# A change to a kernel

A Trainium2 kernel in Tile. Each change is traced through the code before it is run; then its result is given, and at the end why.

## The inputs

From the reference program:

~~~python
kernel_name = 'mk_conv_seq_d2_conv_nchw384_70bf76'
~~~

The reference program's inputs, by name, type and shape:

~~~text
x: float32 [8, 384, 32, 32]
L0_conv_w_qkv: float32 [1152, 384]
L0_conv_b_qkv: float32 [1152]
L0_conv_w_proj: float32 [384, 384]
L0_conv_b_proj: float32 [384]
L0_conv_g1: float32 [384]
L0_conv_beta1: float32 [384]
L0_conv_g2: float32 [384]
L0_conv_beta2: float32 [384]
L0_conv_w_fc1: float32 [1536, 384]
L0_conv_b_fc1: float32 [1536]
L0_conv_w_fc2: float32 [384, 1536]
L0_conv_b_fc2: float32 [384]
L1_conv_dw_w: float32 [384, 1, 7, 7]
L1_conv_dw_b: float32 [384]
L1_conv_ln_w: float32 [384]
L1_conv_ln_b: float32 [384]
L1_conv_w1: float32 [384, 1536]
L1_conv_b1: float32 [1536]
L1_conv_grn_gamma: float32 [1536]
L1_conv_grn_beta: float32 [1536]
L1_conv_w2: float32 [1536, 384]
L1_conv_b2: float32 [384]
~~~

## The kernel

This version passes the check below. Parts that the changes do not touch are left out, as marked.

~~~python
import heapq
from contextlib import ExitStack
import concourse.bass as bass
import concourse.tile as tile
from concourse import mybir
from concourse._compat import with_exitstack
from concourse.masks import make_identity
F32 = mybir.dt.float32
AF = mybir.ActivationFunctionType
ALU = mybir.AluOpType
AX = mybir.AxisListType
P = 128
B, C, H, W = 8, 384, 32, 32
N = H * W
CT = C // P
HEADS, HD = 8, 48
NP = HEADS // 2
HID = 4 * C
HT = HID // P
KS, PAD = 7, 3
HP, WP = H + 2 * PAD, W + 2 * PAD
NH = N // 2
KT = N // P
VW = HD + 1
CM = 2
NC = HT // CM
U = 0.857
SCALE = HD ** -0.5
EPS0, EPS1, GRN_EPS = 1e-5, 1e-6, 1e-6
SUM_LOW, SUM_HIGH = 1e-25, 1e25
FORMS = (
# ... lines 32 to 47 left out
ORDER = (0, NP - 1, 1, 2)
DENSE = []
# ... lines 50 to 52 left out
_WIDTHS = [
# ... lines 54 to 61 left out
NVEC = _n
class Flow:
    def __init__(self):
        self.now, self.n, self.due, self.inside = 0.0, 0, [], False
    def pe(self, us):
        self.now += us
        if self.inside:
            return
        self.inside = True
        while self.due and self.due[0][0] <= self.now:
            at, _, chain, paced = heapq.heappop(self.due)
            self._step(chain, at, paced)
        self.inside = False
    def _step(self, chain, at, paced):
        wait = next(chain, None)
        if wait is not None:
            self.n += 1
            heapq.heappush(self.due, ((at if paced else self.now) + wait, self.n, chain, paced))
    def spawn(self, chain, paced=False):
        self._step(chain, self.now, paced)
        return chain
    def finish(self, chain):
        if chain is None:
            return
        self.due = [d for d in self.due if d[2] is not chain]
        heapq.heapify(self.due)
        inside, self.inside = self.inside, True
        for _ in chain:
            pass
        self.inside = inside
# ... lines 92 to 105 left out
):
    nc = tc.nc
    PSUM = bass.MemoryType.PSUM
    const = ctx.enter_context(tc.tile_pool(name="const", bufs=1))
    one = ctx.enter_context(tc.tile_pool(name="one", bufs=1))
    two = ctx.enter_context(tc.tile_pool(name="two", bufs=2))
    three = ctx.enter_context(tc.tile_pool(name="three", bufs=3))
    ring = ctx.enter_context(tc.tile_pool(name="ring", bufs=9))
    small = ctx.enter_context(tc.tile_pool(name="small", bufs=4))
    dram = ctx.enter_context(tc.tile_pool(name="dram", bufs=4, space=bass.MemoryType.DRAM))
    ps_s = ctx.enter_context(tc.tile_pool(name="ps_s", bufs=2, space=PSUM))
    ps_o = ctx.enter_context(tc.tile_pool(name="ps_o", bufs=4, space=PSUM))
    flow = Flow()
    s_fc2 = dram.tile([P, len(FORMS), 4 * P], F32, tag="s_fc2", bufs=1, name="s_fc2")
    s_w2 = dram.tile([P, len(FORMS), 4 * P], F32, tag="s_w2", bufs=1, name="s_w2")
    s_w1 = dram.tile([P, HT // 2, 4, P], F32, tag="s_w1", bufs=1, name="s_w1")
    def half(h):
        return slice(h * NH, (h + 1) * NH)
    def image_of(t, b):
        return t[b] if isinstance(b, int) else t[bass.ds(b, 1)].rearrange("o c n -> (o c) n")
    def load_x(b, tag):
        xt = one.tile([P, CT, N], F32, tag=tag, name=f"{tag}_{b}")
        src = image_of(x, b).rearrange("(c p) n -> p c n", p=P)
        for h in range(2):
            nc.sync.dma_start(out=xt[:, :, half(h)], in_=src[:, :, half(h)])
        return xt
    vec = const.tile([P, NVEC], F32, name="vec")
    wqkv = const.tile([P, 3 * CT * C], F32, name="wqkv")
    wqk_sb = wqkv[:, : 2 * CT * C].rearrange("p (c m o) -> p c m o", c=CT, o=P)
    wv_sb = wqkv[:, 2 * CT * C :].rearrange("p (c o) -> p c o", c=CT)
    wproj_sb = const.tile([P, CT, C], F32, name="wproj_sb")
    ident = const.tile([P, P], F32, name="ident")
    ones = const.tile([P, P], F32, name="ones")
    eps0 = const.tile([P, 1], F32, name="eps0")
    eps1 = const.tile([P, 1], F32, name="eps1")
    pad = const.tile([P, CT, HP, WP], F32, name="pad")
    v = const.tile([P, KT, HEADS * VW + 64 - VW], F32, name="v")
    attn = const.tile([P, NP, NH], F32, name="attn")
    low = const.tile([P, 1], F32, name="low")
    high = const.tile([P, 1], F32, name="high")
    bqk = const.tile([P, 2 * CT], F32, name="bqk")
    bv = const.tile([P, NP], F32, name="bv")
    bout = const.tile([P, CT], F32, name="bout")
    bfc1 = const.tile([P, HT], F32, name="bfc1_f")
    b1 = const.tile([P, HT], F32, name="b1_f")
    b2 = const.tile([P, CT], F32, name="b2_f")
    def col(name, i):
        at, width = VEC[name]
        assert i < width
        return vec[:, at + i : at + i + 1]
    def inner(ct):
        return pad[:, ct, PAD : PAD + H, PAD : PAD + W]
    def image(ap):
        return ap.rearrange("p (h w) -> p h w", h=H)
    def o_tile(name):
        return ps_o.tile([P, NH], F32, tag="o", name=name)
    def weighted(dst, part, name, k):
        if k == 0:
            nc.vector.tensor_scalar(dst, part, col(name, 0), None, ALU.mult)
        else:
            nc.vector.scalar_tensor_tensor(dst, part, col(name, k), dst, ALU.mult, ALU.add)
    def column_sums(ps, i, weights, rows=slice(0, P)):
        nc.tensor.matmul(out=ps[rows, i : i + 1], lhsT=weights, rhs=ones[:, 0:1], start=True, stop=True)
        flow.pe(0.2)
    def columns(name):
        at, width = VEC[name]
        return vec[:, at : at + width]
    class Weights:
        def __init__(self, plan, held=None):
            self.todo = list(plan)
            self.tiles = {}
            self.held, self.owed = held, 0
            for _ in range(9):
                self.load()
        def release(self):
            self.held = None
            owed, self.owed = self.owed, 0
            for _ in range(owed):
                self.load()
        def load(self):
            if self.todo and self.todo[0][0][0] == self.held:
                self.owed += 1
            elif self.todo:
                key, source = self.todo.pop(0)
                t = ring.tile([P, 6 * P], F32, tag="w", name="_".join(str(k) for k in key))
                if source is not None:
                    nc.sync.dma_start(out=t[:, : source.shape[1]], in_=source)
                self.tiles[key] = t.rearrange("p (k o) -> p k o", o=P)
        def at(self, *key):
            return self.tiles[key]
        def used(self, *key):
            del self.tiles[key]
            self.load()
    def chunk(w, c):
        return w[:, c * 6 * P : (c + 1) * 6 * P]
    RAW = ("A11", "A12", "A21", "A22", "A31", "A32")
    def plan_fc1(tag):
        return [((f"fc1_{tag}", c), chunk(wfc1, c)) for c in range(NC)]
    def plan_fc2(tag):
        return [((f"fc2_{tag}", a), chunk(wfc2, c)) for c, a in enumerate(RAW)]
    def block_of(w, m, k):
        at = ((m - 1) * HT + 4 * (k - 1)) * P
        return w[:, at : at + 4 * P]
    def plan_thirds(name, w, sums):
        plan = []
        for i, form in enumerate(FORMS):
            plain = form[0] == "a"
            plan.append(((name, i), block_of(w, int(form[1]), int(form[2])) if plain else sums[:, i, :]))
        return plan
    def plan_fc2_fast(tag):
        return plan_thirds(f"fc2_{tag}", wfc2, s_fc2)
    def plan_w1(tag, fast=True):
        plan = []
        for i in range(NC):
            plan.append(((f"w1_{tag}", i, "A"), chunk(w1, i)))
            if fast:
                plan.append(((f"w1_{tag}", i, "S"), s_w1[:, i, :, :].rearrange("p j o -> p (j o)")))
        return plan
    def plan_w2(tag, fast=True):
        if fast:
            return plan_thirds(f"w2_{tag}", w2, s_w2)
        return [((f"w2_{tag}", a), chunk(w2, c)) for c, a in enumerate(RAW)]
    def linear(lhsT, rhs, nk, name):
        ps = ps_s.tile([P, N], F32, tag="s", name=name)
        for k in range(nk):
            for h in range(2):
                nc.tensor.matmul(
                    out=ps[:, half(h)],
                    lhsT=lhsT(k),
# ... lines 235 to 237 left out
                )
            flow.pe(2 * U)
        return ps
    def linear_half(lhsT, rhs, nk, h, name):
        ps = o_tile(name)
        for k in range(nk):
            nc.tensor.matmul(out=ps, lhsT=lhsT(k), rhs=rhs(k)[:, half(h)], start=(k == 0), stop=(k == nk - 1))
            flow.pe(U)
        return ps
    def accumulate(bank, pairs):
        for k, (lhsT, rhs) in enumerate(pairs):
            nc.tensor.matmul(out=bank, lhsT=lhsT, rhs=rhs, start=k == 0, stop=k == len(pairs) - 1)
            flow.pe(U)
    table = [None]
    def ln_table():
        if table[0] != "ln":
            nc.scalar.preload_act_table_set("natural_log_exp_and_others")
        table[0] = "ln"
    def other_table(dst, src, function, **kw):
        nc.scalar.activation(dst, src, function, **kw)
        table[0] = None
    def layernorm(src, dst, h, eps, g, name, switch, spare=False, spaced=False, slow=1.0):
        cols = h if isinstance(h, slice) else half(h)
        if isinstance(h, slice):
            h = h.start
        width = cols.stop - cols.start
        if spare:
            a, *squares = (attn[:, i, :width] for i in range(4))
            rstd = a
        else:
            a = one.tile([P, NH], F32, tag="ln_a", name=f"{name}_a{h}")[:, :width]
        nc.vector.tensor_tensor(a, src[:, 0, cols], src[:, 1, cols], ALU.add)
        nc.vector.tensor_tensor(a, a, src[:, 2, cols], ALU.add)
        yield 2.6 * slow
        total = o_tile(f"{name}_sum{h}")[:, :width]
        nc.tensor.matmul(out=total, lhsT=ones, rhs=a, start=True, stop=True)
        flow.pe(U * width / NH)
        yield 0.8
        for ct in range(CT):
            nc.vector.scalar_tensor_tensor(dst[:, ct, cols], total, -1.0 / C, src[:, ct, cols], ALU.mult, ALU.add)
        yield 0.8 * slow
        if not spare:
            squares = [three.tile([P, NH], F32, tag="ln_sq", name=f"{name}_sq{h}_{ct}")[:, :width] for ct in range(CT)]
        for ct in range(CT):
            nc.scalar.activation(squares[ct], dst[:, ct, cols], AF.Square)
            if spaced:
                yield 1.7
        yield 0.8 if spaced else 1.8 * slow
        nc.vector.tensor_tensor(squares[0], squares[0], squares[1], ALU.add)
        nc.vector.tensor_tensor(squares[0], squares[0], squares[2], ALU.add)
        yield 1.8 * slow
        var = o_tile(f"{name}_var{h}")[:, :width]
        nc.tensor.matmul(out=var, lhsT=ones, rhs=squares[0], start=True, stop=True)
        flow.pe(U * width / NH)
        yield 0.8
        if not spare:
            rstd = one.tile([P, NH], F32, tag="ln_rstd", name=f"{name}_rstd{h}")[:, :width]
        if switch:
            ln_table()
        nc.scalar.activation(rstd, var, AF.Ln, bias=eps, scale=1.0 / C)
        nc.scalar.activation(rstd, rstd, AF.Exp, scale=-0.5)
        yield (2.6 if switch else 1.2) * slow
        for ct in range(CT):
            nc.vector.scalar_tensor_tensor(dst[:, ct, cols], dst[:, ct, cols], col(g, ct), rstd, ALU.mult, ALU.mult)
    def abreast(*args, parts=(0, 1)):
        chains = [layernorm(*args[:2], h, *args[2:], spare=(h is parts[1])) for h in parts]
        while chains:
            waits = []
            for chain in list(chains):
                wait = next(chain, None)
                if wait is None:
                    chains.remove(chain)
                else:
                    waits.append(wait)
            if waits:
                yield 1.4 * max(waits)
    def both(*args, slow=1.0):
        for h in range(2):
            yield from layernorm(*args[:2], h, *args[2:], slow=slow)
    def pieces(at):
        for i in range(2 * CT):
            own = 16 * i + (16 if i >= CT else 0)
            other = 64 * (i % 2) + HD
            yield at(NP - 1)[own : own + 16], at(i // 2)[other : other + 16]
    def qk(b, xn):
        big = one.tile([P, HT * N], F32, tag="big", name=f"qk_{b}")
        parts = big[:, : 2 * NP * N].rearrange("p (i m n) -> p i m n", i=2, m=NP)
        for m in range(CT):
            for i in range(2):
                at = i * CT + m
                def evict(dst, ps):
                    nc.scalar.activation(dst, ps, AF.Identity, bias=bqk[:, at : at + 1], scale=1.0 if i else SCALE)
                args = lambda k: wqk_sb[:, k, at, :], lambda k: xn[:, k, :], CT
                if (m, i) != (CT - 1, 1):
                    evict(parts[:, i, m, :], linear(*args, f"qk_{b}_{at}"))
        moves = [(own, other) for i in range(2) for own, other in pieces(lambda m: parts[:, i, m, :])]
        for own, other in moves[:-2]:
            nc.sync.dma_start(out=own, in_=other)
        def last_tile():
            for h in range(2):
                evict(parts[:, 1, CT - 1, half(h)], linear_half(*args, h, f"qk_{b}_last_{h}"))
            for own, other in moves[-2:]:
                nc.sync.dma_start(out=own, in_=other)
        return parts[:, 0], parts[:, 1], last_tile
    def heads(t):
        return v[:, t, : HEADS * VW].rearrange("p (h w) -> p h w", w=VW)
    def values(b, xn):
        for t in range(KT):
            ps = o_tile(f"v_{b}_{t}")
            for k in range(CT):
                nc.tensor.matmul(
                    out=ps[:, :C],
                    lhsT=xn[:, k, t * P : (t + 1) * P],
# ... lines 351 to 353 left out
                )
            flow.pe(3 * U * C / NH)
            nc.scalar.copy(heads(t)[:, :, :HD], ps[:, :C].rearrange("p (h d) -> p h d", h=HEADS))
    def proj(b, xt, qh):
        for ct in range(CT):
            ps = o_tile(f"proj_{b}_{qh}_{ct}")
            for m in range(CT):
                nc.tensor.matmul(
                    out=ps,
                    lhsT=wproj_sb[:, m, ct * P : (ct + 1) * P],
                    rhs=attn[:, m, :],
                    start=(m == 0),
                    stop=(m == CT - 1),
                )
            flow.pe(CT * U)
            nc.vector.scalar_tensor_tensor(
                xt[:, ct, half(qh)], ps, bout[:, ct : ct + 1], xt[:, ct, half(qh)], ALU.add, ALU.add
            )
    def average(b, qh, m, outs, sums, backs):
        tag = f"{b}_{qh}_{m}"
        nc.scalar.copy(attn[:, m, :], outs[0])
        yield 0.6
        nc.vector.tensor_tensor(attn[:, m, :], outs[1], attn[:, m, :], ALU.add)
        at = (qh * NP + m) * 8
        part = sums[:, at : at + 8]
        rows = attn[HD : HD + 65 : 64, m, :]
        nc.sync.dma_start(out=part, in_=rows.rearrange("j (a e) -> j a e", e=8))
        yield 2.8
        inv = small.tile([P, 8], F32, tag="inv", name=f"inv_{tag}")
        nc.vector.reciprocal(inv, part)
        back = backs[m] = dram.tile([2, NH], F32, tag=f"back{m}", name=f"back_{tag}")
# ... lines 385 to 387 left out
        while NP - 1 not in backs:
            yield 1.0
        for i, (own, other) in enumerate(pieces(lambda k: attn[:, k, :])):
            if i // 2 == m:
                nc.sync.dma_start(out=other, in_=own)
        yield 2.0
        r = two.tile([P, NH], F32, tag="r", name=f"r_{tag}")
# ... lines 395 to 400 left out
        yield 2.4
        nc.vector.tensor_tensor(attn[:, m, :], attn[:, m, :], r, ALU.mult)
    def attention(b, xt, qT, kT, last_tile, xn, first=None):
        sums = two.tile([P, 2 * NP * 8], F32, tag="sums", name=f"sums_{b}")
        outs, chains, ps, backs = {}, {}, {}, ({}, {})
        def scores(qh, m, t):
            s = ps_s.tile([P, 2, NH], F32, tag="s", name=f"s_{b}_{qh}_{m}_{t}")
            for j in range(2):
                for i in range(2):
                    k0 = t * P + 64 * i
                    nc.tensor.matmul(
                        out=s[64 * i : 64 * i + 64, j, :],
                        lhsT=kT[64 * j : 64 * j + HD, m, k0 : k0 + 64],
# ... lines 414 to 416 left out
                    )
            flow.pe(U)
            p = three.tile([P, 2, NH], F32, tag="p", name=f"p_{b}_{qh}_{m}_{t}")
            nc.scalar.activation(p, s, AF.Exp)
            return p
        def product(qh, m, t, p):
            if t == 0:
                for i in range(2):
                    outs[i] = o_tile(f"o_{b}_{qh}_{m}_{i}")
            for i in range(2):
                keys = slice(64 * i, 64 * i + 64)
                for j in range(2):
                    at = (2 * m + j) * VW
                    nc.tensor.matmul(
                        out=outs[i][64 * j : 64 * j + 64, :],
                        lhsT=v[keys, t, at : at + 64],
                        rhs=p[keys, j, :],
                        start=(t == 0),
                        stop=(t == KT - 1),
                    )
            flow.pe(U)
            if t == KT - 1:
                chains[qh, m] = flow.spawn(average(b, qh, m, dict(outs), sums, backs[qh]))
        steps = [(qh, m, t) for qh in range(2) for m in ORDER for t in range(KT)]
        ln_table()
        ln = None
        for n in range(len(steps) + 2):
            if n == 2:
                last_tile()
            if n < len(steps):
                ps[n] = scores(*steps[n])
            if n >= 2:
                product(*steps[n - 2], ps.pop(n - 2))
            if n - 2 == len(steps) // 2 + 6:
                flow.finish(first)
                for m in (NP - 1, *range(CT)):
                    flow.finish(chains[0, m])
                proj(b, xt, 0)
                ln = flow.spawn(layernorm(xt, xn, 0, eps0, "g2", f"ln2_{b}", False, spaced=True))
        def rest():
            for m in (NP - 1, *range(CT)):
                flow.finish(chains[1, m])
            for seen, op in ((low, ALU.min), (high, ALU.max)):
                ext = small.tile([P, 1], F32, tag="ext", name=f"ext_{b}_{op.name}")
                nc.vector.tensor_reduce(ext, sums, AX.X, op)
                nc.vector.tensor_tensor(seen, seen, ext, op)
            proj(b, xt, 1)
        return ln, rest
    def exact_attention(xt, qT, kT):
        nc.vector.memset(attn, 0.0)
        for qt in range(N // P):
            for m in range(NP):
                for j in range(2):
                    q0 = qt * P
                    head = 2 * m + j
                    rows = slice(64 * j, 64 * j + HD)
                    tag = f"{qt}_{head}"
                    s = ps_s.tile([P, N], F32, tag="s", name=f"xs_{tag}")
                    for h in range(2):
                        nc.tensor.matmul(
                            out=s[:, half(h)], lhsT=qT[rows, m, q0 : q0 + P], rhs=kT[rows, m, half(h)], start=True, stop=True
                        )
                    nmax = small.tile([P, 1], F32, tag="nmax", name=f"xnmax_{tag}")
                    nc.vector.tensor_reduce(nmax, s, AX.X, ALU.max, negate=True)
                    p = three.tile([P, N], F32, tag="p", name=f"xp_{tag}")
                    rsum = small.tile([P, 1], F32, tag="rsum", name=f"xrsum_{tag}")
                    nc.scalar.activation(p, s, AF.Exp, bias=nmax, accum_out=rsum)
                    nc.vector.reciprocal(rsum, rsum)
                    nc.vector.tensor_scalar(p, p, rsum, None, ALU.mult)
                    pT = three.tile([P, KT, P], F32, tag="p", name=f"xpT_{tag}")
                    for g in range(2):
                        ps = ps_o.tile([P, 4, P], F32, tag="o", name=f"xt_{tag}_{g}")
                        for i in range(4):
                            t = 4 * g + i
                            nc.tensor.transpose(ps[:, i, :], p[:, t * P : (t + 1) * P], ident)
                        nc.scalar.copy(pT[:, 4 * g : 4 * g + 4, :], ps)
                    o = o_tile(f"xo_{tag}")
                    orow = slice(64 * j, 64 * j + HD)
                    for t in range(KT):
                        nc.tensor.matmul(
                            out=o[orow, :P],
                            lhsT=v[:, t, head * VW : head * VW + HD],
# ... lines 499 to 501 left out
                        )
                    nc.vector.tensor_copy(attn[orow, m, q0 % NH : q0 % NH + P], o[orow, :P])
            if (qt + 1) * P % NH == 0:
                for own, other in pieces(lambda k: attn[:, k, :]):
                    nc.sync.dma_start(out=other, in_=own)
                proj("x", xt, qt * P // NH)
    def gelu_half(hid, m, h, xn, weights, wname, name):
        w = weights.at(wname, m // CM)[:, m % CM * CT : (m % CM + 1) * CT, :]
        ps = linear_half(lambda k: w[:, k, :], lambda k: xn[:, k, :], CT, h, f"{name}_{h}_{m}")
        other_table(hid[:, m, half(h)], ps, AF.Gelu, bias=bfc1[:, m : m + 1])
    def difference(dst, more, less):
        nc.scalar.mul(dst, less, -1.0)
        nc.gpsimd.dma_start(out=dst, in_=more, accum_op=ALU.add)
    def pad_half(xt, r, n):
        rows = slice(n * H // 2, (n + 1) * H // 2)
        nc.scalar.copy(inner(r)[:, rows, :], xt[:, r, half(n)].rearrange("p (h w) -> p h w", w=W))
    def add_first(xt, r, n, bank):
        dst = xt[:, r, half(n)]
        nc.vector.scalar_tensor_tensor(dst, bank, col("bfc2", r), dst, ALU.add, ALU.add)
    def mlp(b, xt, xn, weights, tag, ln, rest, before_fc2):
        hid = one.tile([P, HT * N], F32, tag="big", name=f"hid_{b}").rearrange("p (m n) -> p m n", m=HT)
        e = [three.tile([P, 2, NH], F32, tag="p", name=f"fc2_e_{b}_{i}") for i in range(2)]
        wa = f"fc1_{tag}"
        flow.finish(ln)
        for m in range(HT):
            gelu_half(hid, m, 0, xn, weights, wa, f"fc1_{b}")
            if m == 3 and rest:
                rest()
                ln = flow.spawn(layernorm(xt, xn, 1, eps0, "g2", f"ln2_{b}", True))
        flow.finish(ln)
        for m in range(HT):
            gelu_half(hid, m, 1, xn, weights, wa, f"fc1_{b}")
# ... lines 534 to 540 left out
        bias = lambda r: col("bfc2", r)
        by_thirds(xt, hid, e, True, weights, f"fc2_{tag}", bias, lambda r, n: pad_half(xt, r, n), f"fc2_{b}")
    def by_thirds(xt, hid, e, made, weights, wname, column, done, name):
# ... lines 544 to 547 left out
        spare = three.tile([P, 2, NH], F32, tag="p", name=f"{name}_spare")
        count = iter(range(len(FORMS)))
        def product(pairs):
            n = next(count)
            if n % 2:
                bank = ps_s.tile([P, 2, NH], F32, tag="s", name=f"{name}_p{n}")[:, 0, :]
            else:
                bank = o_tile(f"{name}_p{n}")
            w = weights.at(wname, n)
            accumulate(bank, [(w[:, k, :], pairs[k // 2][:, k % 2, :]) for k in range(4)])
            weights.used(wname, n)
            return bank
        def copy(dst, bank):
            nc.scalar.copy(dst, bank)
            return dst
        def temporary(key):
            return two.tile([P, NH], F32, tag="r", name=f"{name}_{key}")
        def bias(r, dst, part):
            nc.vector.scalar_tensor_tensor(dst, part, column(r), dst, ALU.add, ALU.add)
        def op(dst, x, y, which=ALU.add):
            nc.vector.tensor_tensor(dst, x, y, which)
        def both_pairs(dst, x, y, which=ALU.add):
            for i in range(2):
                op(dst[i], x[i], y[i], which)
                yield 1.6
        def adding(dst, src):
            for i in range(2):
                nc.gpsimd.dma_start(out=dst[i], in_=src[i], accum_op=ALU.add)
# ... lines 576 to 635 left out
    def mlp_by_halves(b, xt, xn, weights, ln, rest, between):
        hid = one.tile([P, HT * N], F32, tag="big", name=f"hid_{b}").rearrange("p (m n) -> p m n", m=HT)
# ... lines 638 to 658 left out
    def keep(b, xt):
        kept = dram.tile([C, N], F32, tag="kept", name=f"kept_{b}")
        nc.sync.dma_start(out=kept.rearrange("(c p) n -> p c n", p=P), in_=xt)
        return kept
    def convolution(acc, us, slow=0, y0=0, y1=H, ready=tuple(range(CT))):
        done = [0] * CT
        ct, n = None, 0
# ... lines 666 to 680 left out
    def block_differences(acc):
        b11, b12, b21, b22 = (acc[:, s, half(n)] for s in range(2) for n in range(2))
        t1, t2, t3, t4 = (attn[:, i, :] for i in range(4))
        yield 3.0
        for dst, one_, other in ((t1, b12, b11), (t2, b22, t1), (t3, b22, b12), (t4, b21, t2)):
            nc.vector.tensor_tensor(dst, one_, other, ALU.subtract)
            yield 1.2
    def grn_up(b, acc, weights, tag):
        y = one.tile([P, HT * N], F32, tag="big", name=f"y_{b}").rearrange("p (m n) -> p m n", m=HT)
        gx = small.tile([P, HT], F32, tag="gx", name=f"gx_{b}")
# ... lines 691 to 694 left out
        def finish(m):
            other_table(y[:, m, :], y[:, m, :], AF.Gelu, bias=b1[:, m : m + 1])
        def squares(i):
            for m in (i, i + HT // 2):
                waste = spent[i].rearrange("p a n -> p (a n)")
                nc.scalar.activation(waste, y[:, m, :], AF.Square, accum_out=gx[:, m : m + 1])
        for i in range(HT // 2):
# ... lines 702 to 705 left out
            spent[i] = ps_s.tile([P, 2, NH], F32, tag="s", name=f"h_{b}_{i}_5")
            p5 = spent[i][:, 0, :]
            c11, c12, c21, c22 = (y[:, m, half(n)] for m in (i, j) for n in range(2))
            def product(*pairs):
                bank = o_tile(f"h_{b}_{i}")
                accumulate(bank, list(pairs))
                return bank
            def plus(dst, bank, part):
                nc.vector.tensor_tensor(dst, bank, part, ALU.add)
# ... lines 715 to 733 left out
    def grn_up_straight(b, acc, weights, tag):
        y = one.tile([P, HT * N], F32, tag="big", name=f"y_{b}").rearrange("p (m n) -> p m n", m=HT)
        gx = small.tile([P, HT], F32, tag="gx", name=f"gx_{b}")
        for i in range(HT // 2):
            raw = weights.at(f"w1_{tag}", i, "A")
            for m, tiles in ((i, (0, 1, 2)), (i + HT // 2, (5, 3, 4))):
                ps = linear(lambda k: raw[:, tiles[k], :], lambda k: acc[:, k, :], CT, f"h_{b}_{m}")
                other_table(y[:, m, :], ps, AF.Gelu, bias=b1[:, m : m + 1])
                nc.scalar.activation(ps, y[:, m, :], AF.Square, accum_out=gx[:, m : m + 1])
            weights.used(f"w1_{tag}", i, "A")
        return y, gx
    def grn_down_straight(b, y, kept, weights, tag, index, todo):
        rows = [r for r, _ in todo]
        res = []
        def load():
            if len(res) < len(todo):
                r, part = todo[len(res)]
                t = three.tile([P, NH], F32, tag="res", name=f"res_{b}_{r}_{part.start}")[:, : part.stop - part.start]
                nc.sync.dma_start(out=t, in_=kept[r * P : (r + 1) * P, part])
                res.append(t)
        for _ in range(3):
            load()
        for n, (r, part) in enumerate(todo):
# ... lines 757 to 771 left out
    LAST = [slice(i * W, j * W) for i, j in ((0, 13), (13, 22), (22, 32))]
    def places():
        def flat(t):
            return t.rearrange("p c n -> p (c n)")
        na, nb = LAST[0].stop, N - LAST[0].stop
        spans_a = [(flat(one.tile([P, CT, N], F32, tag="xn", name="y_xn")), 6), (flat(v), 6)]
        spans_b = [(flat(one.tile([P, CT, N], F32, tag=tag, name=f"y_{tag}")), 5) for tag in ("x", "acc")]
        spans_b += [(flat(three.tile([P, 2, NH], F32, tag="p", name=f"y_p{i}")), 1) for i in range(2)]
        a = [t[:, i * na : (i + 1) * na] for t, n in spans_a for i in range(n)]
        b = [t[:, i * nb : (i + 1) * nb] for t, n in spans_b for i in range(n)]
        def at(k, part):
            if part.start == 0:
                return a[k]
            return b[k][:, part.start - na : part.stop - na]
        return at
    def last_up(acc, y, n, gx, weights):
        part, wa = LAST[n], f"w1_{B - 1}_{n}"
# ... lines 789 to 800 left out
    def grn_scale(b, gx, weights, tag, y=None):
# ... lines 802 to 806 left out
        mean = small.tile([P, 1], F32, tag="gmean", name=f"gmean_{b}")
# ... lines 808 to 810 left out
        scale = small.tile([P, HT], F32, tag="gscale", name=f"gscale_{b}")
# ... lines 812 to 822 left out
    row_scale = {}
    def scaled(b, w, key, spare=False):
        s = (int(key[2]) - 1) * HT // 2
        if spare:
            for k in range(HT // 2):
                nc.scalar.mul(w[:, k, :], w[:, k, :], row_scale[b][:, s + k : s + k + 1])
            return w
        factors = row_scale[b][:, s : s + HT // 2].unsqueeze(2).to_broadcast((P, HT // 2, P))
        nc.vector.tensor_tensor(w, w, factors, ALU.mult)
        return w
    def load_kept(b, kept):
        t = one.tile([P, CT, N], F32, tag="x", name=f"kept_{b}")
        nc.sync.dma_start(out=t, in_=kept.rearrange("(c p) n -> p c n", p=P))
        return t
    def grn_down(b, y, xt, weights, tag, index):
        e = [three.tile([P, 2, NH], F32, tag="p", name=f"w2_e_{b}_{i}") for i in range(2)]
        def done(r, n):
            nc.sync.dma_start(out=image_of(out, index)[r * P : (r + 1) * P, half(n)], in_=xt[:, r, half(n)])
        by_thirds(xt, y, e, False, weights, f"w2_{tag}", lambda r: b2[:, r : r + 1], done, f"o2_{b}")
    def sequence(*chains):
        for chain in chains:
            yield from chain
    def after(first, chain, us=0):
        if us:
            yield us
        while first is not None and first.gi_frame is not None:
            yield 1.0
        yield from chain
    def load_wqkv():
        nc.scalar.dma_start(out=wv_sb, in_=wv.rearrange("p (c o) -> p c o", c=CT))
        nc.scalar.dma_start(out=wqk_sb, in_=wqk.rearrange("p (c m o) -> p c m o", c=CT, o=P))
    def folds(weights):
        t = two.tile([P, NH], F32, tag="r", name="wv_beta1")[:, :C]
        for k in range(CT):
            weighted(t, wv_sb[:, k, :], "beta1", k)
        u = one.tile([P, CT, N], F32, tag="acc", name="fc1_beta2").rearrange("p c n -> p (c n)")
# ... lines 859 to 878 left out
        for ct in range(CT):
# ... lines 880 to 888 left out
    def prepare(weights):
        def blocks(name):
            t = one.tile([P, CT, N], F32, tag="acc", name=name).rearrange("p c n -> p (c n)")
            return t.rearrange("p (j k o) -> p j k o", j=4, o=P)
        def sums(t):
            a11, a21, a22, a12 = (t[:, j] for j in range(4))
            nc.vector.tensor_tensor(a22, a21, a22, ALU.add)
            nc.vector.tensor_tensor(a21, a11, a21, ALU.subtract)
            nc.vector.tensor_tensor(a11, a22, a11, ALU.subtract)
            nc.vector.tensor_tensor(a12, a12, a11, ALU.subtract)
        order = ("S2", "S3", "S1", "S4")
        def load_blocks(w, name, *which):
            t = one.tile([P, CT, N], F32, tag="acc", name=name).rearrange("p c n -> p (c n)")
            parts = []
            for j, (m, k) in enumerate(which):
                parts.append(t[:, j * 4 * P : (j + 1) * 4 * P])
                nc.gpsimd.dma_start(out=parts[j], in_=block_of(w, m, k))
            return parts
        def spare(name):
            return three.tile([P, NH], F32, tag="res", name=name)
        def sub(dst, x, y):
            nc.vector.tensor_tensor(dst, x, y, ALU.subtract)
        def add(dst, x, y):
            nc.vector.tensor_tensor(dst, x, y, ALU.add)
        def forms(name, w, store):
            def keep_form(i, t):
                nc.gpsimd.dma_start(out=store[:, i, :], in_=t)
# ... lines 916 to 935 left out
            yield 2.0
            nc.vector.tensor_scalar(a12, a12, -1.0, None, ALU.mult)
            keep_form(12, a12)
            nc.vector.tensor_scalar(a23, a23, -1.0, None, ALU.mult)
            keep_form(14, a23)
            a21, a22, a31, a32, a33, a12 = load_blocks(w, f"{name}_b", (2, 1), (2, 2), (3, 1), (3, 2), (3, 3), (1, 2))
            x, y = spare(f"{name}_v"), spare(f"{name}_w")
            nc.gpsimd.dma_start(out=x, in_=block_of(w, 2, 3))
            yield 18.0
            add(x, x, a33)
# ... lines 946 to 957 left out
            keep_form(1, a32)
        yield from forms("fc2", wfc2, s_fc2)
        weights.release()
        t = blocks("w1_sums")
        tiles = w1.rearrange("p (i a o) -> p i a o", a=6, o=P)
        for j, a in enumerate((0, 5, 3, 1)):
            nc.gpsimd.dma_start(out=t[:, j], in_=tiles[:, :, a, :])
        yield 12.0
        sums(t)
        yield 4.0
        for j, key in enumerate(order):
            nc.gpsimd.dma_start(out=s_w1[:, :, int(key[1]) - 1, :], in_=t[:, j])
        for i in range(0, HT // 2, CT):
            t = one.tile([P, CT, N], F32, tag="acc", name=f"w1_lnb_{i}").rearrange("p c n -> p (c n)")
            t = t[:, : CT * 6 * P]
            nc.gpsimd.dma_start(out=t, in_=w1[:, i * 6 * P : (i + CT) * 6 * P])
            t = t.rearrange("p (i a o) -> p i a o", a=6, o=P)
            yield 10.0
            ps = o_tile(f"b1_{i}")
            for r, order in enumerate(((0, 1, 2), (5, 3, 4))):
                dst = t[:, :, order[0], :]
                nc.vector.tensor_scalar(dst, dst, col("lnb", 0), None, ALU.mult)
                for k in (1, 2):
                    nc.vector.scalar_tensor_tensor(dst, t[:, :, order[k], :], col("lnb", k), dst, ALU.mult, ALU.add)
            yield 3.0
            for r, a in enumerate((0, 5)):
                for k in range(CT):
                    column_sums(ps, r * CT + k, t[:, k, a, :])
                m = i + r * HT // 2
                nc.vector.tensor_tensor(b1[:, m : m + CT], ps[:, r * CT : (r + 1) * CT], columns("b1")[:, m : m + CT], ALU.add)
        for r in range(CT):
            t = blocks(f"w2_gbeta_{r}")
            for s in range(2):
                nc.gpsimd.dma_start(out=t[:, s], in_=chunk(w2, 2 * r + s).rearrange("p (k o) -> p k o", o=P))
            yield 8.0
            h = HT // 2
            for s in range(2):
                g = columns("gbeta")[:, s * h : (s + 1) * h].unsqueeze(2).to_broadcast((P, h, P))
                nc.vector.tensor_tensor(t[:, s], t[:, s], g, ALU.mult)
            nc.vector.tensor_tensor(t[:, 0], t[:, 0], t[:, 1], ALU.add)
            for k in range(1, h):
                nc.vector.tensor_tensor(t[:, 0, 0, :], t[:, 0, 0, :], t[:, 0, k, :], ALU.add)
            yield 4.0
            ps = o_tile(f"b2_{r}")
            column_sums(ps, 0, t[:, 0, 0, :])
            nc.vector.tensor_tensor(b2[:, r : r + 1], ps[:, :1], col("b2", r), ALU.add)
        yield from forms("w2", w2, s_w2)
    def main():
        nc.gpsimd.memset(ones, 1.0)
        nc.gpsimd.memset(eps0, EPS0)
        nc.gpsimd.memset(eps1, EPS1)
        xn = load_x(0, "xn")
        nc.scalar.dma_start(out=vec, in_=vecs)
        load_wqkv()
        ln_table()
        flow.finish(abreast(xn, xn, eps0, "g1", "ln1_0", False))
        nc.scalar.dma_start(out=wproj_sb, in_=wproj.rearrange("p (c o) -> p c o", c=CT))
        xt = load_x(0, "x")
        for t in range(KT):
            nc.gpsimd.memset(v[:, t, :], 1.0)
        nc.gpsimd.memset(bv, 0.0)
        nc.gpsimd.memset(pad, 0.0)
        nc.gpsimd.memset(low, 1.0)
        nc.gpsimd.memset(high, 1.0)
        make_identity(nc, ident)
        plan = plan_fc1(0) + plan_fc2_fast(0)
        for b in range(1, B):
            if b < B - 1:
                plan += plan_fc1(b) + plan_fc2_fast(b)
            else:
                for h in range(2):
                    plan += plan_fc1(f"{b}_{h}") + plan_fc2(f"{b}_{h}")
            plan += plan_w1(b - 1, b < B - 1)
            if b == B - 1:
                plan += plan_w1(f"{b}_0", False)
            plan += plan_w2(b - 1, b < B - 1)
        plan += plan_w1(f"{B - 1}_1", False) + plan_w1(f"{B - 1}_2", False)
        plan += plan_w2(f"{B - 2}_b", False)[4:] + plan_w2(B - 1, False)
        weights = Weights(plan, "fc2_0")
        t = three.tile([P, 2, NH], F32, tag="p", name="wqk_beta1").rearrange("p a n -> p (a n)")[:, : 2 * C]
        for k in range(CT):
            weighted(t, wqk_sb[:, k, :, :].rearrange("p m o -> p (m o)"), "beta1", k)
        values(0, xn)
        ps = o_tile("bqk")
        for i in range(2 * CT):
            column_sums(ps, i, t[:, i * P : (i + 1) * P])
        nc.vector.tensor_tensor(bqk, ps[:, : 2 * CT], columns("bqk"), ALU.add)
        nc.vector.tensor_scalar(bqk[:, :CT], bqk[:, :CT], SCALE, None, ALU.mult)
        state = {"xn": xn, "conv": None, "acc": None, "norm1": None, "norm3": None}
        kept = {}
        def start_conv(b, us, slow=0):
            state["acc"] = one.tile([P, CT, N], F32, tag="acc", name=f"acc_{b}")
            state["conv"] = flow.spawn(convolution(state["acc"], us, slow), paced=True)
        def next_norms(b, ln=None):
            if b > 0:
                acc = state["acc"]
                flow.finish(state["conv"])
                norm = abreast(acc, acc, eps1, "lnw", f"ln3_{b - 1}", True)
                norm = sequence(norm, block_differences(acc)) if b < B - 1 else after(ln, norm)
                state["norm3"] = flow.spawn(norm)
            if b + 1 < B:
                xn = state["xn"] = load_x(b + 1, "xn")
                state["norm1"] = flow.spawn(
                    after(state["norm3"], both(xn, xn, eps0, "g1", f"ln1_{b + 1}", True, slow=1.8), 24 if b else 6)
                )
        def next_values(b):
            if b < B:
                flow.finish(state["norm1"])
                values(b, state["xn"])
        last = wqkv[:, : CT * N].rearrange("p (c n) -> p c n", c=CT)
        def last_norm(part, slow):
            return layernorm(last, last, part, eps1, "lnw", f"ln3_{B - 1}", True, slow=slow)
        ready = [], []
        def last_convolution(h, ct, ln=None):
            if ct < 0:
                next_norms(B - 1, ln)
                return
            ready[h].append(ct)
            if ct == 0:
                rows = (LAST[0].stop // W, H) if h else (0, LAST[0].stop // W)
                conv = convolution(last, 0.86 if h else 0.6, 0, *rows, ready[h])
                state["conv"] = flow.spawn(after(state["conv"], conv), paced=True)
                if h == 0:
                    state["norm_a"] = flow.spawn(after(state["conv"], last_norm(LAST[0], 2.0)))
        for b in range(B):
            qT, kT, last_tile = qk(b, state["xn"])
            if b == 0:
                folding = flow.spawn(folds(weights))
                preparing = flow.spawn(after(folding, prepare(weights)))
            xn = one.tile([P, CT, N], F32, tag="xn", name=f"xn2_{b}")
            ln2, rest = attention(b, xt, qT, kT, last_tile, xn, folding if b == 0 else None)
            if b < B - 1:
                mlp(b, xt, xn, weights, b, ln2, rest, lambda: next_norms(b))
            else:
                acc = state["acc"]
                mlp_by_halves(b, xt, xn, weights, ln2, rest, last_convolution)
            kept[b] = keep(b, xt)
            if b + 1 < B:
                acc = state["acc"]
            if b == 0:
                xt = load_x(b + 1, "x")
# ... lines 1099 to 1102 left out
            if b < B - 1:
                xt = load_kept(b - 1, kept.pop(b - 1))
            flow.finish(state["norm3"])
            if b < B - 1:
                y, gx = grn_up(b - 1, acc, weights, b - 1)
                start_conv(b, 1.46 if b == B - 2 else 1.8, 10)
                scale = flow.spawn(grn_scale(b - 1, gx, weights, b - 1, y))
                next_values(b + 1)
                flow.finish(scale)
                grn_down(b - 1, y, xt, weights, b - 1, b - 1)
                xt = load_x(b + 1, "x")
            else:
                norm_b = flow.spawn(after(state["conv"], last_norm(LAST[1], 1.0)))
                norm_c = flow.spawn(after(norm_b, last_norm(LAST[2], 1.2)))
                y, gx = grn_up_straight(b - 1, acc, weights, b - 1)
                scale = flow.spawn(grn_scale(b - 1, gx, weights, b - 1))
                flow.finish(state["norm_a"])
                sums = small.tile([P, CT, HT], F32, tag="gx_last", bufs=1, name="gx_last")
                y_last = places()
                last_up(last, y_last, 0, sums, weights)
                flow.finish(scale)
                halves = lambda k, part: y[:, k, part]
                blocks = [(r, half(n)) for r in range(CT) for n in range(2)]
                args = b - 1, halves, kept[b - 1], weights
                grn_down_straight(*args, b - 1, b - 1, blocks[:-1])
        flow.finish(state["conv"])
        flow.finish(norm_b)
        last_up(last, y_last, 1, sums, weights)
# ... lines 1131 to 1135 left out
        for i in range(1, CT):
            nc.vector.tensor_tensor(gx, gx, sums[:, i, :], ALU.add)
        scale = flow.spawn(grn_scale(B - 1, gx, weights, B - 1))
        grn_down_straight(*args, f"{B - 2}_b", B - 2, blocks[-1:])
        flow.finish(scale)
        blocks = [(r, part) for r in range(CT) for part in LAST]
        grn_down_straight(B - 1, y_last, kept[B - 1], weights, B - 1, B - 1, blocks)
    engines = {nc.tensor.engine, nc.vector.engine, nc.scalar.engine, nc.gpsimd.engine, nc.sync.engine}
    with tc.manual_schedule(engines=engines):
        main()
    def exact_path():
        load_wqkv()
        with tc.For_i(0, B) as b:
# ... lines 1149 to 1156 left out
            xn = one.tile([P, CT, N], F32, tag="xn", name="xn2_x")
# ... lines 1158 to 1161 left out
            acc = one.tile([P, CT, N], F32, tag="acc", name="acc_x")
# ... lines 1163 to 1168 left out
    fine = small.tile([P, 2], F32, tag="fine", name="fine")
# ... lines 1170 to 1174 left out
    again = small.tile([P, 1], mybir.dt.int32, tag="again", name="again")
# ... lines 1176 to 1180 left out
def _vectors(i):
    import numpy as np
    def tiles(a):
        a = np.asarray(a)
        return a.reshape(-1, P).T
    def pairs(a):
        a = np.asarray(a)
        t = np.zeros((NP, 2, 64), a.dtype)
        t[:, :, :HD] = a.reshape(NP, 2, HD)
        return t.reshape(NP, P).T
    bqkv = np.asarray(i["L0_conv_b_qkv"])
    parts = {
        "bqk": np.concatenate([tiles(bqkv[:C][DENSE]), tiles(bqkv[C : 2 * C][DENSE])], 1),
        "bv": pairs(bqkv[2 * C :]),
        "bproj": tiles(i["L0_conv_b_proj"]),
        "g1": tiles(i["L0_conv_g1"]),
        "beta1": tiles(i["L0_conv_beta1"]),
        "g2": tiles(i["L0_conv_g2"]),
# ... lines 1199 to 1211 left out
def _arrays(i):
    import numpy as np
    def rows(a):
        a = np.asarray(a)
        return a.reshape(-1, P, a.shape[1]).transpose(1, 0, 2).reshape(P, -1)
    def columns(a):
        a = np.asarray(a)
        return a.reshape(-1, P, a.shape[1] // P, P).transpose(1, 2, 0, 3).reshape(P, -1)
    def in_pairs(a):
        a = np.asarray(a).reshape(CT, P, 2, HT // 2, P)
        order = ((0, 0), (1, 0), (2, 0), (1, 1), (2, 1), (0, 1))
        return np.stack([a[k, :, r] for k, r in order], 2).reshape(P, -1)
# ... lines 1224 to 1235 left out
def kernel(**inputs):
# ... lines 1237 to 1240 left out
    arrays, args = {}, []
    for name, a in _arrays(inputs).items():
        a = np.ascontiguousarray(a)
        arrays[f"in_{name}"] = a
        args.append(nc.dram_tensor(f"in_{name}", a.shape, mybir.dt.from_np(a.dtype), kind="ExternalInput").ap())
    args.append(nc.dram_tensor("out_y", (B, C, N), F32, kind="ExternalOutput").ap())
# ... lines 1247 to 1251 left out
~~~

## The check

Each version is built for the chip and then run in the instruction-level simulator with its race detector on. The run must end, and the outputs must be finite and agree with the reference within bounds. A version can fail by a data race, a semaphore race, a deadlock, NaN or inf, wrong values, a read of memory that it has not written, or a refusal by the build. The simulator fills memory that was never written with NaN and refuses most reads of bytes that still belong to an earlier tile. Tile gives a tile its slot at its first write; tiles of one tag take their slots in the order in which the code first writes them, while other ready work may be reordered; a deadlock over slots is found when the kernel is built.

## Change 1, to the kernel above

~~~diff
--- before.py
+++ after.py
@@ -256,25 +256,47 @@
     def other_table(dst, src, function, **kw):
         nc.scalar.activation(dst, src, function, **kw)
         table[0] = None
-    def layernorm(src, dst, h, eps, g, name, switch, spare=False, spaced=False, slow=1.0):
+    def token_sums(t, name, fold):
+        width = t.shape[-1]
+        if fold is None:
+            total = o_tile(name)[:, :width]
+            nc.tensor.matmul(out=total, lhsT=ones, rhs=t, start=True, stop=True)
+            flow.pe(U * width / NH)
+            return [(total, slice(0, width))]
+        rows = [slice(0, 64), slice(64, P)]
+        parts = [(fold, slice(0, width))]
+        if fold == "columns":
+            parts = [(j, slice(j * width // 2, (j + 1) * width // 2)) for j in range(2)]
+        for j, cols in parts:
+            nc.gpsimd.dma_start(out=t[rows[j], cols], in_=t[rows[1 - j], cols], accum_op=ALU.add)
+        yield 4.5
+        totals = []
+        for j, cols in parts:
+            total = o_tile(f"{name}_{j}")[:, : cols.stop - cols.start]
+            for i in rows:
+                nc.tensor.matmul(out=total[i, :], lhsT=ones[rows[j], :64], rhs=t[rows[j], cols], start=True, stop=True)
+            flow.pe(U * width / NH / 2)
+            totals.append((total, cols))
+        return totals
+    def layernorm(src, dst, h, eps, g, name, switch, spare=None, spaced=False, slow=1.0, fold=None):
         cols = h if isinstance(h, slice) else half(h)
         if isinstance(h, slice):
             h = h.start
         width = cols.stop - cols.start
         if spare:
-            a, *squares = (attn[:, i, :width] for i in range(4))
+            a, *squares = (t[:, :width] for t in spare())
             rstd = a
         else:
             a = one.tile([P, NH], F32, tag="ln_a", name=f"{name}_a{h}")[:, :width]
         nc.vector.tensor_tensor(a, src[:, 0, cols], src[:, 1, cols], ALU.add)
         nc.vector.tensor_tensor(a, a, src[:, 2, cols], ALU.add)
         yield 2.6 * slow
-        total = o_tile(f"{name}_sum{h}")[:, :width]
-        nc.tensor.matmul(out=total, lhsT=ones, rhs=a, start=True, stop=True)
-        flow.pe(U * width / NH)
+        totals = yield from token_sums(a, f"{name}_sum{h}", fold)
         yield 0.8
         for ct in range(CT):
-            nc.vector.scalar_tensor_tensor(dst[:, ct, cols], total, -1.0 / C, src[:, ct, cols], ALU.mult, ALU.add)
+            for total, part in totals:
+                to, of = dst[:, ct, cols][:, part], src[:, ct, cols][:, part]
+                nc.vector.scalar_tensor_tensor(to, total, -1.0 / C, of, ALU.mult, ALU.add)
         yield 0.8 * slow
         if not spare:
             squares = [three.tile([P, NH], F32, tag="ln_sq", name=f"{name}_sq{h}_{ct}")[:, :width] for ct in range(CT)]
@@ -286,21 +308,26 @@
         nc.vector.tensor_tensor(squares[0], squares[0], squares[1], ALU.add)
         nc.vector.tensor_tensor(squares[0], squares[0], squares[2], ALU.add)
         yield 1.8 * slow
-        var = o_tile(f"{name}_var{h}")[:, :width]
-        nc.tensor.matmul(out=var, lhsT=ones, rhs=squares[0], start=True, stop=True)
-        flow.pe(U * width / NH)
+        totals = yield from token_sums(squares[0], f"{name}_var{h}", fold)
         yield 0.8
         if not spare:
             rstd = one.tile([P, NH], F32, tag="ln_rstd", name=f"{name}_rstd{h}")[:, :width]
         if switch:
             ln_table()
-        nc.scalar.activation(rstd, var, AF.Ln, bias=eps, scale=1.0 / C)
+        for var, part in totals:
+            nc.scalar.activation(rstd[:, part], var, AF.Ln, bias=eps, scale=1.0 / C)
         nc.scalar.activation(rstd, rstd, AF.Exp, scale=-0.5)
         yield (2.6 if switch else 1.2) * slow
         for ct in range(CT):
             nc.vector.scalar_tensor_tensor(dst[:, ct, cols], dst[:, ct, cols], col(g, ct), rstd, ALU.mult, ALU.mult)
-    def abreast(*args, parts=(0, 1)):
-        chains = [layernorm(*args[:2], h, *args[2:], spare=(h is parts[1])) for h in parts]
+    def averages():
+        return [attn[:, i, :] for i in range(4)]
+    def weight_places(name):
+        return [three.tile([P, 2, NH], F32, tag="p", name=f"{name}_{i}")[:, j, :] for i in range(2) for j in range(2)]
+    def abreast(*args, places=averages, fold=True, factor=1.4):
+        chains = [
+            layernorm(*args[:2], h, *args[2:], spare=places if h else None, fold=h if fold else None) for h in range(2)
+        ]
         while chains:
             waits = []
             for chain in list(chains):
@@ -310,7 +337,7 @@
                 else:
                     waits.append(wait)
             if waits:
-                yield 1.4 * max(waits)
+                yield factor * max(waits)
     def both(*args, slow=1.0):
         for h in range(2):
             yield from layernorm(*args[:2], h, *args[2:], slow=slow)
@@ -452,7 +479,7 @@
                 for m in (NP - 1, *range(CT)):
                     flow.finish(chains[0, m])
                 proj(b, xt, 0)
-                ln = flow.spawn(layernorm(xt, xn, 0, eps0, "g2", f"ln2_{b}", False, spaced=True))
+                ln = flow.spawn(layernorm(xt, xn, 0, eps0, "g2", f"ln2_{b}", False, spaced=True, fold="columns"))
         def rest():
             for m in (NP - 1, *range(CT)):
                 flow.finish(chains[1, m])
@@ -1010,7 +1037,7 @@
         nc.scalar.dma_start(out=vec, in_=vecs)
         load_wqkv()
         ln_table()
-        flow.finish(abreast(xn, xn, eps0, "g1", "ln1_0", False))
+        flow.finish(abreast(xn, xn, eps0, "g1", "ln1_0", False, fold=False))
         nc.scalar.dma_start(out=wproj_sb, in_=wproj.rearrange("p (c o) -> p c o", c=CT))
         xt = load_x(0, "x")
         for t in range(KT):
@@ -1057,9 +1084,10 @@
                 state["norm3"] = flow.spawn(norm)
             if b + 1 < B:
                 xn = state["xn"] = load_x(b + 1, "xn")
-                state["norm1"] = flow.spawn(
-                    after(state["norm3"], both(xn, xn, eps0, "g1", f"ln1_{b + 1}", True, slow=1.8), 24 if b else 6)
-                )
+                name = f"ln1_{b + 1}"
+                places = (lambda: weight_places(name)) if b else averages
+                norm = abreast(xn, xn, eps0, "g1", name, True, places=places, factor=1.8)
+                state["norm1"] = flow.spawn(after(state["norm3"], norm, 30 if b else 6))
         def next_values(b):
             if b < B:
                 flow.finish(state["norm1"])
~~~

### Trace

1. Hunks in order.
   - `token_sums` is new. It makes the column total with one matmul (`fold is None`), or folds 64 partitions onto the other 64 with an accumulating DMA and then runs K=64 matmuls. It uses tag "o" (ps_o, 4 slots).
   - `layernorm`: `spare` becomes a callable, and `total`/`var` become lists of (bank, columns).
   - `averages`, `weight_places` (two tiles of tag "p", 3 slots) and `abreast` with `places`, `fold`, `factor`.
   - `attention`: ln2 of half 0 takes `fold="columns"`.
   - `main`: the first norm takes `fold=False`. In `next_norms`, norm1 becomes `abreast` with delay 30 instead of 24, its places being attn for b=0 and tag "p" for b≥1.

2. Is `token_sums` usable when `fold is None`? It contains `yield 4.5`, so it is always a generator. `return [(total, slice(0, width))]` becomes the value of `yield from`. In `abreast`, `fold=h if fold else None` gives 0 for h=0. The test is `fold is None`, so 0 is not mistaken for no fold, and `0 == "columns"` is false.

3. The integer fold by hand, h=0: the DMA does `t[0:64] += t[64:128]`. The matmuls then take `ones[0:64, :64]` and `t[0:64]`, giving out [64,512] at partitions 0–63 and then 64–127. The contraction over 64 rows of pairwise sums equals the old sum over 128. For h=1 the roles swap: rows 64–127 receive and are contracted. All 128 output partitions are written.

4. The columns fold, width 512: j=0 writes rows 0–63, columns 0–255, reading rows 64–127 of the same columns. j=1 writes rows 64–127, columns 256–511, reading rows 0–63 there. Do the two DMAs touch common bytes? Columns 0–255 and 256–511 are disjoint for both source and destination, so the Trainium skill's warning that an accumulate can lose another write to the same bytes (DMA page) does not bite. Each matmul reads the rows and columns that its own DMA wrote, so Tile orders it behind that DMA.

5. DMA legality: `nc.gpsimd.dma_start(..., accum_op=ALU.add)` is on the queue the skill's DMA page requires for accumulation. Both sides are fp32 SBUF with partition in dim 0.

6. PSUM. Both matmuls of a `total` use `start=True` in one bank. Does the second clear the first's bits harmfully? The PSUM page gives the zero region as bank × written quadrants: 0–1 for the first, 2–3 for the second; neither accumulates. Different row tiles of one tiling mode into one bank and quadrant, unordered, would be a collision, but within one `total` both matmuls use `rows[j]`, the same row tile. j=0 and j=1 call `o_tile` separately, and so do the two halves in `abreast`. Row tiles 0 and 64 therefore never share a bank while their tiles are live.

7. Readers: `dst[:, ct, cols][:, part]` and `rstd[:, part]` cover 0–255 and 256–511, or the whole width. `rstd` is fully written before Exp. Each Vector instruction has one PSUM input.

8. Can ps_o run out in attention? With `columns`, two totals are live from their matmuls until the readers after `yield 0.8`. Each (qh, m) holds two outs. At a change of m, `average` copies outs[0] at spawn and reads outs[1] after 0.6. The next `scores` calls `flow.pe(U)`, 0.857, so that read is emitted before the next `product` with t=0. Worst: 2 totals + 2 outs = 4 slots. It fits exactly. If `flow.finish(ln)` drains the chain at the start of `mlp`, readers are emitted directly after each pair, and var's two tiles follow the release of the totals.

9. prepare at b=0 also uses "o". In the printed `b1`/`b2` stretches the first write (`column_sums`) and the reading add fall in one chain step. `Flow.inside` bars nested steps, so that slot is not held across other code.

10. norm1 abreast holds two banks at once, where `both` held one. norm3 already held two beside by_thirds, which alternates ps_o and ps_s. For grn_up each `product` takes one bank, but its full set of live banks lies in lines left out. No printed line shows five live.

11. Places for b=0: `averages` is attn, and norm3 is None, so `block_differences` does not use attn then. For b≥1 attn holds t1..t4 for grn_up after norm3; the "p" tiles avoid it. `weight_places` yields 2×2 = 4 APs of [P,512]: a = p0[:,0], squares = p0[:,1], p1[:,0], p1[:,1]. All are written before reading.

12. Can tag "p" deadlock? `mlp` makes e[0], e[1], and by_thirds a `spare`: three slots. norm1 starts when 30 has passed and norm3 has finished. norm3 now lasts about 1.4 × (2.6+4.5+0.8+0.8+1.8+1.8+4.5+0.8+2.6) ≈ 28, plus 7.8 for block_differences, plus rounding to matmul steps: roughly 36–43 µs.

13. If FORMS has about 15 entries (`keep_form(14)` suggests so), by_thirds lasts 15 × 4 × 0.857 ≈ 51 µs. One "p" slot may thus be wanted near its end, and the second only some 15 µs later at Square. A deadlock needs e[0], e[1] and `spare` all to have later uses on Vector after that point. Those uses are in lines left out, so this stays open; nothing printed shows such a use.

14. Afterwards, `next_values(b + 1)` finishes norm1 before `grn_down` makes its own e tiles, and before the next attention's p. `places()` runs only in the last trip, after every norm1. So the later side of the tag closes.

15. ln_a and ln_rstd have one slot each. norm1 is behind norm3 through `after(state["norm3"], ...)`, and ln2's half 1 is closed by `flow.finish(ln)` in mlp before its second loop. In the last trip `after(ln, norm)` orders norm3 behind ln2; norm_a waits for a whole convolution, and its exact start is in unseen lines.

16. Old callers: printed uses of `spare=` and `fold` agree with the new signature. `both` passes neither. exact_path is left out and cannot be checked.

17. Weighing: arithmetic, banks, row tiles and DMA overlap all close. The remaining doubt is slot timing, "p" beside by_thirds and "o" beside grn_up, which would be a deadlock at build. The riskiest new access is the pair of accumulating DMAs on one tile, closed by `parts = [(j, slice(j * width // 2, (j + 1) * width // 2)) ...]`. A pass is expected, with deadlock the main alternative.

Verdict before the run: it passes the check (chance of passing: 73 in 100).

### Result

The version deadlocked.

~~~text
DeadlockException: Deadlock detected!
Tile ln1_2_1_3390 (needed by I-3486, InstActivation from kernel.py::304) is waiting for a slot of tag 'p' of pool 'three' (bufs=3); all of that tag's slots are held by ln1_2_0_3387, ln1_2_0_3388, ln1_2_1_3389.
Tile w1_0_5_S_3522 (needed by I-3523, InstDMACopy from kernel.py::192) is waiting for a slot of tag 'w' of pool 'ring' (bufs=9); all of that tag's slots are held by w1_0_1_A_3334, w1_0_1_S_3348, w1_0_2_A_3359, w1_0_2_S_3375, w1_0_3_A_3393, w1_0_3_S_3407, w1_0_4_A_3418, w1_0_4_S_3471, w1_0_5_A_3473.
Tile h_0_1_3509 (needed by I-3510, InstMatmult from kernel.py::249) is waiting for a slot of tag 'o' of pool 'ps_o' (bufs=4); all of that tag's slots are held by h_0_1_3476, h_0_1_3491, h_0_1_3496, h_0_1_3504.
If the tiles on a line above must be live at the same time, raise bufs= for their tag or give some of them another tag.
  line 1275, in kernel: with tile.TileContext(nc) as tc:
~~~

## Trying a fix

The first line has `ln1_2_1_3390` waiting for a slot of tag 'p' while `ln1_2_0_3387`, `ln1_2_0_3388` and `ln1_2_1_3389` hold all three. Each name occurs twice because `weight_places` puts `three.tile(...)` inside `for i in range(2) for j in range(2)`, so it makes a tile for every pair (i, j): four tiles, not the two that step 11 assumed. `layernorm` takes them as `a` and three squares. `a` serves again as `rstd`, and the first two squares await their sum with the third, so none is free when the third Square (I-3486) needs 3390. The waits of `w1_0_5_S_3522` and `h_0_1_3509` likely follow from the blocked ScalarE queue. A repair must make two tiles and slice each twice. More slots would hide the slip. No other printed comprehension repeats an allocation this way.

~~~diff
--- before.py
+++ after.py
@@ -324,5 +324,6 @@
         return [attn[:, i, :] for i in range(4)]
     def weight_places(name):
-        return [three.tile([P, 2, NH], F32, tag="p", name=f"{name}_{i}")[:, j, :] for i in range(2) for j in range(2)]
+        tiles = [three.tile([P, 2, NH], F32, tag="p", name=f"{name}_{i}") for i in range(2)]
+        return [t[:, j, :] for t in tiles for j in range(2)]
     def abreast(*args, places=averages, fold=True, factor=1.4):
         chains = [
~~~

Two tiles now give four disjoint halves, so the norm needs two of three slots of tag 'p', and the failed run already granted three there. `next_values(b + 1)` ends the norm before `grn_down` asks for its own. The open risk is a hidden wait on 'o': the norm holds two banks for each total beside `grn_up`, whose live banks lie in left-out lines, and 'o' has four. Later trips may also meet `by_thirds` at another moment. A pass is more likely. Chance of passing: 77 in 100.

The patched version passed the check.

The pass confirms that the shortage lay in `weight_places`; the patched version was not run on a chip. The patch cures the fault and gives up nothing. Two statements fail: "the first two squares await their sum with the third" (`squares[0]` does, but the add that last reads `squares[1]` needs no third, and would free its slot; that add is written after a `yield`, so it likely stands on VectorE behind work of `grn_up` that waits for ScalarE, though those lines are left out), and "two banks for each total" (with `fold=h` each total has one; two chains make two). "must make two tiles" overstates: three fit three slots.

## Why change 1 failed

A comprehension evaluates its element expression once per pass, and each `three.tile(...)` call makes a tile of its own, equal names or not; the tiles live together may not outnumber the tag's slots. Before the change norm1 ran through `both`, whose chains came one after the other and took "ln_a", "ln_rstd" and the three slots of "ln_sq", so it asked for no "p" tile.

On a chip. The build stops while the instructions are being ordered, so no program exists and nothing reaches a chip.

The trace in hindsight. Step 11 went wrong. It states that `weight_places` "yields 2×2 = 4 APs of [P,512]: a = p0[:,0], squares = p0[:,1], p1[:,0], p1[:,1]", and step 1 had already written "two tiles of tag "p", 3 slots". Counting calls against `bufs=3` and following `rstd = a` to the chain's end would have shown before any run that the chain asks for four tiles of a tag with three slots, and so depends on `squares[1]` being released before the third Square.

Steps 12 and 13 reached the right tag, but step 13 built its doubt on that count. It expected one slot to be wanted and then a second at Square, and its claim that a deadlock needs `e[0]`, `e[1]` and `spare` all to have later uses is false: the chain's own tiles can fill the tag. Step 17 therefore ranked the risk as "p" beside by_thirds, where the message names no tile of by_thirds among the holders. Step 10's worry about "o" beside grn_up names the tag of a line of the message, but none of the holders there is a bank of norm1. The patched version passed with the banks of "o" left as they were, which fits that line being a consequence.

To carry over. When a change makes tiles inside a comprehension, count how many times the tile() call is evaluated, not how many names or indices it uses, and compare the tiles live together with the tag's `bufs`.
